# A change to a kernel

A Trainium2 kernel in raw Bass. Each change is traced through the code before it is run; then its result is given, and at the end why.

## The inputs

From the reference program:

~~~python
kernel_name = 'mk_perceiver_d2_seqx_r8_e2c65c'
~~~

The reference program's inputs, by name, type and shape:

~~~text
x: float32 [4, 128, 128]
ctx_1024: float32 [4, 2048, 128]
L0_xattn_Wq: float32 [128, 128]
L0_xattn_bq: float32 [128]
L0_xattn_Wk: float32 [128, 128]
L0_xattn_bk: float32 [128]
L0_xattn_Wv: float32 [128, 128]
L0_xattn_bv: float32 [128]
L0_xattn_Wo: float32 [128, 128]
L0_xattn_bo: float32 [128]
L0_attn_W_in: float32 [128, 512]
L0_attn_conv_w: float32 [256, 1, 4]
L0_attn_conv_b: float32 [256]
L0_attn_W_x: float32 [256, 40]
L0_attn_W_dt: float32 [8, 256]
L0_attn_b_dt: float32 [256]
L0_attn_A_log: float32 [256, 16]
L0_attn_D: float32 [256]
L0_attn_W_out: float32 [256, 128]
L0_ffn_w_gate: float32 [512, 128]
L0_ffn_w_up: float32 [512, 128]
L0_ffn_w_down: float32 [128, 512]
L1_xattn_Wg: float32 [128, 128]
L1_xattn_bg: float32 [128]
L1_xattn_Wo: float32 [128, 128]
L1_xattn_bo: float32 [128]
L1_attn_w_qkv: float32 [384, 128]
L1_attn_w_proj: float32 [128, 128]
L1_attn_b_proj: float32 [128]
L1_attn_rel_bias_table: float32 [32, 16]
L1_ffn_W1: float32 [512, 128]
L1_ffn_b1: float32 [512]
L1_ffn_W2: float32 [128, 512]
L1_ffn_b2: float32 [128]
~~~

## The kernel

This version passes the check below. Parts that the changes do not touch are left out, as marked.

~~~python
from contextlib import ExitStack
import concourse.bass as bass
from concourse import mybir
ALU = mybir.AluOpType
ACT = mybir.ActivationFunctionType
F32 = mybir.dt.float32
BF16 = mybir.dt.bfloat16
AX = mybir.AxisListType.X
P = 128
NB = 4
D = 128
T = NB * P
NH, HD = 16, 8
HG = 4
NG = NH // HG
# ... lines 16 to 33 left out
EARLY = [("x", T), ("ident", P), ("wqT", D), ("wkT", D), ("wvT", D)]
COLS = [("bq", 1), ("bk", 1), ("bv", 1), ("head_mask", HG), ("conv_b", DH), ("b_dt", DH), ("d_skip", DH),
        ("a_log", DH * NS), ("b1", IC), ("bg", 1), ("one_hot", BC), ("woT", D), ("head_rows", D)]
LATE = [("w_in", 4 * P), ("w_x", DH * DBC), ("w_dt", DH * P), ("w_out", DH * D), ("w_gateT", INNER),
        ("w_upT", INNER), ("w_downT", INNER), ("w1T", INNER), ("w2T", INNER), ("wgT", D), ("wo1", D),
        ("wqkvT", 3 * D), ("w_projT", D), ("bias_table", NH), ("bias_hot", 2 * P)]
ROWS = ["bo0", "bo1", "b_proj", "b2"]
LAG = 2
INVERSE, INVERSE_T, VALUES, SCALE, PROJECT, ADD, RSTD, NORM, TURN = 6, 7, 8, 9, 10, 11, 11, 12, 13
def due(t, stage):
    b = (t - stage) // NG
    return b if (t - stage) % NG == 0 and 0 <= b < NB else None
# ... lines 46 to 52 stand in the diff
              (3, 4, [(3, 0), (5, 0)], (4, 0))]
def places(fields):
    at, out = 0, {}
    for name, width in fields:
        out[name] = (at, at + width)
        at += width
    return out, at
def two_layers(nc, early, cols, late, rows, ctx_T, taps, ctx, out):
    st = ExitStack()
    with st:
# ... lines 63 to 72 left out
        rows_sb = sb("rows_sb", [P, len(ROWS), D])
        def E(name):
            return early_sb[:, ea[name][0]:ea[name][1]]
        def C(name, i=0, n=1):
            return cols_sb[:, co[name][0] + i:co[name][0] + i + n]
        def L(name):
            return late_sb[:, la[name][0]:la[name][1]]
        def row(name):
            return rows_sb[:, ROWS.index(name), :]
        ident = E("ident")
        ctx_T_sb = sb("ctx_T_sb", [P, NB, NC, P])
        ctx_sb = sb("ctx_sb", [P, NB, NC, D])
# ... lines 85 to 88 left out
        X += [sb(f"x{i}", [P, NB, D])[:, :, :] for i in range(1, 7)]
        xb = sb("xb", [P, NB, D])
# ... lines 91 to 94 left out
        xn = sb("xn", [P, NB, D])
        xn_T = sb("xn_T", [P, T])
# ... lines 97 to 102 left out
        k_groups = sb("k_groups", [P, NG, T])
# ... lines 104 to 113 left out
        def turn(branch, shape, dt=F32, at=None):
# ... lines 115 to 118 left out
            at = used.get(branch, 0) if at is None else at
            used[branch] = at + words
            assert used[branch] <= REGION, (branch, used[branch])
            flat = region[:, at:at + words]
# ... lines 123 to 129 left out
        wz = turn("heads", [2, HG, NG, HG, HD], at=used["ssm"])
# ... lines 131 to 143 left out
        state = turn("ssm", [3, T], at=loop_at)
        c_sb = turn("ssm", [2, T])
        read = turn("ssm", [3, T])
        skip = turn("skip", [DH, P], at=loop_at + 12 * T)
# ... lines 148 to 155 left out
        q_heads = turn("heads", [HG, T], at=8960)
# ... lines 157 to 167 left out
        q_rnd = turn("swiglu", [NB, D])
        xq = sb("xq", [P, NB, D], BF16)
# ... lines 170 to 189 left out
        p2 = turn("gated", [2, 4, 512])
# ... lines 191 to 206 left out
        bank = [st.enter_context(nc.psum_tensor(f"bank{i}", [P, 512], F32)) for i in range(8)]
        def spread_bank(n):
            return 1 if n == 1 else 0
        def drives_before(k):
            return k - DH * sum(n < k // DH for n in BY_PE)
        def spreads_before(n):
            return n - sum(m < n for m in BY_PE)
        def late_proj(b):
            return bank[b - 2][:, 0:P]
# ... lines 216 to 223 stand in the diff
            return bank[4 if v == 0 and i == 1 else 6]
        def v_tok_at(v):
            return bank[6 if v else 4][:, 2 * P:3 * P]
        names = """taps_in early_in cols_in late_in rows_in bias_out bias_in stored consts ones_set eps_set act_step dve_step
            pool_step w_red w_diag w_all w_scaled w_quant bias_vec bias_sb ln_mv ln_rstd xn xnT xnT_sb x_ready
            xb_ready q_ps q_heads wz kv_ps k_first k_sb vT_sb v_tok_ps v_ps v_sb scores neg_max probs probs_T_ps
            probs_T_sb pv inv_sum invT_ps invT_sb spread_ps o_sb attn proj gates_ps conv_ps w_tap u gate_sb dbc_ps
            bc_hi bc_parts dt_sb dt_ps sp_abs sp_exp dt_base delta delta_rest du du_rest read_last skip a_neg pads k_pads b_ps c_ps c_sb
            decay drive drive_pe b_tok_ps b_tok duT duT_sb du_B state read y y2 out_ps q_mul q_rnd h_mul h_rnd xq q_gate xqT xqT_sb gate_ps up_ps silu
            hid hq hqT hqT_sb down g_ps g_sb g_scores c_gate_ps c_gate row_max shift p2 p2T p2T_sb mix mix_sb
            fin ext ext_ps ext_row rng z_inv z_out xnT_all xq8 hid_ps hid_sb h_round h_clip h_q h_q_last down8""".split()
        S = {n: sem("s_" + n) for n in names}
# ... lines 236 to 238 left out
        def done(ins, name):
            return ins.then_inc(S[name], 1)
        block = st.enter_context(nc.Block())
        @block.sync
        def _(sp_):
# ... lines 244 to 246 left out
            sp_.dma_start(cols_sb[:, :], cols).then_inc(S["cols_in"], 16)
            for b in range(1, NB):
                sp_.dma_start(ctx_T_sb[:, b, :, :], ctx_T[b]).then_inc(ctx_T_in[b], 16)
            sp_.dma_start(rows_sb[:, :, :].rearrange("p r d -> p (r d)"),
                          rows.partition_broadcast(P)).then_inc(S["rows_in"], 16)
# ... lines 252 to 260 left out
            sp_.wait_ge(S["x_ready"], 3 * NB)
            by_query = bass.AP(bias_dram, P - 1, [[REL + 1, P], [P * (REL + 2), NH], [1, P]])
            sp_.dma_start(rel_bias[:, :, :], by_query).then_inc(S["bias_in"], 16)
            for b in (0, 2):
                sp_.wait_ge(S["x_ready"], 5 * NB + b + 1)
# ... lines 266 to 268 left out
        def _(pool):
# ... lines 270 to 284 left out
            def add_bias(i, name):
                pool.wait_ge(S["rows_in"], 16)
                if i:
                    pool.wait_ge(S["x_ready"], NB * i)
                else:
                    pool.wait_ge(S["early_in"], 16)
                done(pool.tensor_tensor(xb[:, :, :], X[i], row(name)[:, None, :].to_broadcast([P, NB, D]), ALU.add),
# ... lines 292 to 295 left out
            for j in range(CONV):
                done(pool.tensor_tensor(w_tap[:, j, :], L("w_in")[:, 0:DH * P], w_tap[:, j, :], ALU.mult), "w_tap")
            pool.wait_ge(S["w_scaled"], 1)
            def quantise_weight(i):
# ... lines 300 to 302 left out
                link(pool.tensor_scalar(w_tmp[:, :], L(w_names[i]), w_inv[:, i:i + 1], ROUND, ALU.mult, ALU.add))
# ... lines 304 to 326 left out
        def _(act):
# ... lines 328 to 332 left out
            def rsqrt_var(i, b):
                act.wait_ge(S["ln_mv"], NB * i + b + 1)
                link(act.activation(lnv[:, b:b + 1], mv[:, b, 1:2], ACT.Ln, bias=eps_col[:, :]))
                done(act.activation(rstd[:, b:b + 1], lnv[:, b:b + 1], ACT.Exp, scale=-0.5), "ln_rstd")
            def copy_xn_T(n, b):
                act.wait_ge(S["xnT"], NB * n + b + 1)
                dst = xn_pad[:, b, CONV - 1:] if n == 1 else xn_T[:, b * P:b * P + P]
                if n == 1:
                    act.wait_ge(S["pads"], 2)
                done(act.activation(dst, turned_xn(n, b), ACT.Copy), "xnT_sb")
            def keys(v):
                act.wait_ge(S["kv_ps"], 2 * v + 2 if v else 1)
                act.wait_ge(S["k_pads"], 1)
                for g in range(NG):
                    rows = slice(32 * g, 32 * g + 32)
                    ins = act.activation(k_groups[rows, g, v * P:v * P + P], bank[6][rows, 0:P], ACT.Identity,
                                         bias=C("bk")[rows, :])
# ... lines 350 to 352 left out
            def values(v):
                act.wait_ge(S["kv_ps"], 2 * v + 2)
                done(act.activation(v_T[:, :], kv_bank(v, 1)[:, P:2 * P], ACT.Identity, bias=C("bv")), "vT_sb")
            def channel_inputs(i):
                b0, b1, conv_at, _ = SSM_GROUPS[i]
                n = (b1 - b0) * P
                for hf in range(DH):
                    shared = conv_at[0][0] == conv_at[1][0]
                    act.wait_ge(S["conv_ps"], DH * i + (DH if shared else hf + 1))
                    at, col = conv_at[hf]
                    done(act.activation(u[:, hf, b0 * P:b1 * P], bank[at][:, col:col + n], ACT.Silu,
                                        bias=C("conv_b", hf)), "u")
            def gates(i):
                b0, b1, _, (gate_bank, at) = SSM_GROUPS[i]
                n = (b1 - b0) * P
                act.wait_ge(S["gates_ps"], i + 1)
                done(act.activation(gate[:, :, b0 * P:b1 * P],
                                    bank[gate_bank][:, at:at + DH * n].rearrange("p (h t) -> p h t", h=DH),
                                    ACT.Silu), "gate_sb")
            def heads_out(v):
                act.wait_ge(S["pv"], v + 1)
                if v >= 1:
# ... lines 375 to 384 stand in the diff
                    if ph == 0 and t % NG == 3 and t // NG + 1 < NB:
                        keys(t // NG + 1)
                    if t < 4 * NB:
                        w = ph * 16 + t
                        v, g = w // NG, t % NG
                        act.wait_ge(S["neg_max"], w + 1)
                        if w >= 4:
                            act.wait_ge(S["probs_T_ps"], w - 3)
# ... lines 393 to 402 left out
                        values(0)
                    if ph == 0 and t % NG == 3 and t // NG + 1 < NB:
                        values(t // NG + 1)
                    if due(t, VALUES) is not None:
                        heads_out(ph * NB + due(t, VALUES))
                    if due(t, RSTD) is not None:
                        rsqrt_var(1 if ph == 0 else 5, due(t, RSTD))
                        if ph == 0 and due(t, RSTD) == NB - 1:
# ... lines 411 to 420 stand in the diff
            rsqrt_var(0, 0)
            rsqrt_var(0, 1)
            copy_xn_T(0, 0)
            rsqrt_var(0, 2)
            copy_xn_T(0, 1)
            rsqrt_var(0, 3)
            act.wait_ge(S["cols_in"], 16)
            keys(0)
            copy_xn_T(0, 2)
            copy_xn_T(0, 3)
            done(act.activation(one_hot_b[:, :], C("one_hot", 0, BC), ACT.Copy), "consts")
            done(act.activation(ident_b[:, :], ident, ACT.Copy), "consts")
            done(act.activation(ident_255[:, :], ident[0:2 * IC, 0:2 * IC], ACT.Copy, scale=INV255), "consts")
            a_rates = a_neg[:, :, :].rearrange("p a n -> p (a n)")
            link(act.activation(a_rates, C("a_log", 0, DH * NS), ACT.Exp))
            done(act.activation(a_rates, a_rates, ACT.Copy, scale=-1.0), "a_neg")
# ... lines 437 to 443 left out
            for hf in range(DH):
                done(act.activation(skip[:, hf, :], ident, ACT.Copy, scale=C("d_skip", hf)), "skip")
            act.wait_ge(S["dbc_ps"], 1)
            done(act.activation(dt_low[96:96 + DTR, :], bank[6][96:96 + DTR, :], ACT.Copy), "dt_sb")
            done(act.activation(bc_parts[:, :], bank[6][0:3 * BC, :], ACT.Copy), "bc_hi")
            act.preload_act_table_set("natural_log_exp_and_others")
            for hf in range(DH):
                act.wait_ge(S["dt_ps"], hf + 1)
                done(act.activation(sp[:, hf, 0, :], bank[4 + hf][:, :], ACT.Abs, bias=C("b_dt", hf)), "sp_abs")
# ... lines 453 to 456 left out
            def copy_c(n):
# ... lines 458 to 460 left out
                done(act.activation(c_sb[:, n % 2, :], bank[2][:, :], ACT.Copy), "c_sb")
            def copy_du_T(hf):
                act.wait_ge(S["duT"], hf + 1)
                done(act.activation(du_T[:, :, hf, :], bank[1][:, :].rearrange("p (b c) -> p b c", b=NB), ACT.Copy),
                     "duT_sb")
            def scale_du(n):
                i = BY_PE.index(n)
# ... lines 468 to 472 left out
                for b in range(NB):
                    ins = act.activation(du_B[:, b].rearrange("p h c -> p (h c)"), du_T[:, b].rearrange("p h c -> p (h c)"),
                                         ACT.Copy, scale=b_tok[:, b, n:n + 1])
                done(ins, "du_B")
            act.wait_ge(S["a_neg"], 1)
            for k in range(NS * DH):
# ... lines 479 to 488 left out
                if k == 0:
                    copy_c(0)
                    act.wait_ge(S["b_tok_ps"], 1)
                    done(act.activation(b_tok[:, :, :].rearrange("p b n -> p (b n)"), bank[5][:, 0:NB * NS], ACT.Copy),
# ... lines 493 to 497 left out
            for b in range(NB):
                rsqrt_var(2, b)
# ... lines 500 to 504 left out
            def copy_xq_T(b):
                act.wait_ge(S["xqT"], b + 1)
                done(act.activation(xq_T[:, b * P:b * P + P], turned_xq(b), ACT.Copy), "xqT_sb")
# ... lines 508 to 515 left out
            def copy_hq_T(b):
                act.wait_ge(S["hqT"], b + 1)
                done(act.activation(hq_T[:, b].rearrange("p c t -> p (c t)"),
                                    bank[5 + b % 2][:, 0:256].bitcast(BF16), ACT.Copy), "hqT_sb")
# ... lines 520 to 536 left out
            def copy_g(b):
                act.wait_ge(S["g_ps"], b + 1)
                done(act.activation(g_T[:, b * P:b * P + P], bank[4 + b % 2][:, b * P:b * P + P], ACT.Copy),
                     "g_sb")
            rsqrt_var(3, 0)
            rsqrt_var(3, 1)
            copy_xn_T(2, 0)
            rsqrt_var(3, 2)
            copy_g(0)
            rsqrt_var(3, 3)
            copy_xn_T(2, 1)
            copy_xn_T(2, 2)
            copy_xn_T(2, 3)
# ... lines 550 to 552 left out
            def copy_mix(b):
                act.wait_ge(S["mix"], 4 * (b + 1))
                if b >= 2:
                    act.wait_ge(S["fin"], b - 1)
                done(act.activation(mix_T[:, b % 2, :], bank[6][:, (b % 2) * P:(b % 2) * P + P], ACT.Copy), "mix_sb")
            for b in range(NB):
                act.wait_ge(S["shift"], b + 1)
                for g in range(4):
                    if g == 1 and b >= 1:
                        copy_mix(b - 1)
                    if b >= 2:
# ... lines 564 to 575 stand in the diff
            heads_out(2 * NB - 1)
            rsqrt_var(5, 2)
            rsqrt_var(5, 3)
            act.preload_act_table_set("gelu_and_others")
            for b in (2, 3):
                act.wait_ge(S["xn"], 5 * NB + b + 1)
                done(act.activation(X[5][:, b, :], late_proj(b), ACT.Copy), "x_ready")
            act.wait_ge(S["z_out"], 1)
            for c in range(IC):
                act.wait_ge(S["hid_ps"], c + 1)
                done(act.activation(h_T[:, c, :], bank[c][:, :], ACT.Gelu, scale=zs[:, 0, 5:6],
                                    bias=C("b1", c)), "hid_sb")
# ... lines 588 to 593 left out
            for b in (1, 3):
                act.wait_ge(S["x_ready"], 5 * NB + b + 1)
                act.dma_start(out[b], X[6][:, b, :]).then_inc(S["stored"], 16)
        @block.vector
        def _(dve):
# ... lines 599 to 609 left out
            def moments(i, b):
                if i:
                    dve.wait_ge(S["x_ready"], NB * (i - 1) + b + 1)
                link(dve.bn_stats(stats[:, b, :], X[i][:, b, :]))
                done(dve.bn_aggr(mv[:, b, :], stats[:, b, :]), "ln_mv")
            def normed(i, b):
                dve.wait_ge(S["ln_rstd"], NB * i + b + 1)
                done(dve.tensor_scalar(xn[:, b, :], X[i][:, b, :], mv[:, b, 0:1], rstd[:, b:b + 1],
                                       ALU.subtract, ALU.mult), "xn")
# ... lines 619 to 626 left out
            def reduce_weight(i):
                dve.wait_ge(S["late_in"], 16)
                done(dve.tensor_reduce(w_red[:, i:i + 1], L(w_names[i]), AX, ALU.add if i < 3 else ALU.max,
                                       apply_absolute_value=True), "w_red")
            def weight_sums():
                dve.wait_ge(S["bias_vec"], 1)
                done(dve.tensor_copy(bias_vec[:, :], bank[6][0:NH, 2 * P:4 * P]), "bias_sb")
                link(dve.tensor_reduce(w_pair[:, :], bank[6][0:2, P:2 * P], AX, ALU.max))
                link(dve.tensor_scalar(w_scale[:, 0:3], bank[6][:, 0:3], 1.0 / (INNER * D), 1e-5, ALU.mult, ALU.max))
                done(dve.tensor_scalar(w_diag[:, :], ident[0:2, 0:2], w_pair[:, 0:1], None, ALU.mult), "w_diag")
            def weight_inverses():
                dve.wait_ge(S["w_all"], 1)
# ... lines 639 to 645 stand in the diff
                    if ph == 0:
# ... lines 647 to 653 stand in the diff
                dve.wait_ge(S["probs_T_ps"], w + 1)
                if w // NG >= 2:
                    dve.wait_ge(S["pv"], w // NG - 1)
                done(dve.tensor_copy(probs_T[:, w % (2 * NG)].rearrange("p h k -> p (h k)"),
                                     bank[3 + w % 2][:, :]), "probs_T_sb")
            def scaled(v):
                dve.wait_ge(S["o_sb"], v + 1)
                dve.wait_ge(S["spread_ps"], v + 1)
# ... lines 662 to 678 left out
            def attention(ph):
                i_out = 1 if ph == 0 else 5
                for t in range(STEPS[ph]):
                    if t < 4 * NB:
# ... lines 683 to 690 left out
                            if w >= 4:
                                dve.wait_ge(S["probs"], w - 3)
                            done(dve.tensor_reduce(neg_max[:, w % 4, :], src, AX, ALU.max, negate=True), "neg_max")
                        else:
                            dve.wait_ge(S["bias_in"], 16)
                            dve.wait_ge(S["probs"], w - 2)
                            for j in range(HG):
                                ins = dve.tensor_tensor_reduce(neg_biased[:, t % 3, j, :], src[:, j, :],
# ... lines 699 to 705 stand in the diff
                        dve.wait_ge(S["v_ps"], 1)
# ... lines 707 to 712 stand in the diff
                        scaled(ph * NB + due(t, SCALE))
                    if due(t, ADD) is not None:
                        b = due(t, ADD)
                        v = ph * NB + b
                        dve.wait_ge(S["proj"], v + 1)
                        dve.wait_ge(S["xb_ready"], 1 if ph == 0 else 3)
                        done(dve.tensor_tensor(X[i_out][:, b, :], bank[5][:, 2 * P:3 * P], xb[:, b, :], ALU.add),
                             "x_ready")
                        moments(i_out, b)
                    if due(t, NORM) is not None:
                        normed(i_out, due(t, NORM))
# ... lines 724 to 748 left out
            def affine_bounds(i, w):
                z = zs[:, i, :]
                at = mark(dve.tensor_scalar(z[:, 7:8], rng[:, i, 1:2], z[:, 1:2], 255.0, ALU.mult, ALU.mult))
                done(dve.tensor_tensor(z[:, 5:6], z[:, 0:1], w_scale[:, w:w + 1], ALU.mult), "z_out")
                after(at)
# ... lines 754 to 760 left out
            done(dve.memset(k_groups[:, :, :].rearrange("p g k -> p (g k)"), 0.0), "k_pads")
            dve.wait_ge(S["early_in"], 16)
            moments(0, 0)
            moments(0, 1)
            normed(0, 0)
            moments(0, 2)
            normed(0, 1)
            moments(0, 3)
            queries(0, 0)
            normed(0, 2)
            normed(0, 3)
# ... lines 772 to 777 left out
            for hf in range(DH):
                dve.wait_ge(S["sp_abs"], hf + 1)
                ins = dve.tensor_scalar(du[:, hf, :], bank[4 + hf][:, :], C("b_dt", hf), 0.0, ALU.add, ALU.max)
# ... lines 781 to 797 left out
            for k in range(NS * DH):
# ... lines 799 to 804 left out
                if k // DH in BY_PE:
                    dve.wait_ge(S["drive_pe"], DH * BY_PE.index(k // DH) + k % DH + 1)
# ... lines 807 to 823 left out
            for b in range(NB):
                dve.wait_ge(S["out_ps"], b + 1)
                done(dve.tensor_tensor(X[2][:, b, :], bank[b][:, 0:P], X[1][:, b, :], ALU.add), "x_ready")
                moments(2, b)
            def token_steps(src, size, step, inv, mul, pair, ready, between=()):
                cols = slice(2 * pair, 2 * pair + 2)
                between = list(between) + [None] * 3
                at = mark(dve.tensor_reduce(size[:, cols], src[:, cols, :], AX, ALU.max, apply_absolute_value=True))
                if between[0]:
                    between[0]()
                after(at)
                at = mark(dve.tensor_scalar(step[:, cols], size[:, cols], 1e-5, None, ALU.max))
                if between[1]:
                    between[1]()
                after(at)
                at = mark(dve.reciprocal(inv[:, cols], step[:, cols]))
                if between[2]:
                    between[2]()
                after(at)
                done(dve.tensor_scalar(mul[:, cols], inv[:, cols], 127.0, None, ALU.mult), ready)
            normed(2, 0)
            normed(2, 1)
            dve.wait_ge(S["xn"], 2 * NB + 2)
            token_steps(xn, q_abs, q_step, q_inv, q_mul, 0, "q_mul",
                        [lambda: normed(2, 2), lambda: normed(2, 3)])
# ... lines 849 to 874 left out
            for b in range(NB):
                dve.wait_ge(S["down"], b + 1)
                done(dve.scalar_tensor_tensor(X[3][:, b, :], bank[7 if b % 2 else 0][:, 0:D], h_out[:, b:b + 1],
                                              X[2][:, b, :], ALU.mult, ALU.add), "x_ready")
                moments(3, b)
                if b:
                    normed(3, b - 1)
            normed(3, NB - 1)
# ... lines 883 to 890 left out
            def finish_gated(b):
                dve.wait_ge(S["p2"], 4 * b + 4)
                link(dve.tensor_reduce(sums[:, b:b + 1], part_sum[:, b, :], AX, ALU.add))
                link(dve.reciprocal(inv[:, b:b + 1], sums[:, b:b + 1]))
                dve.wait_ge(S["fin"], b + 1)
                dve.wait_ge(S["xb_ready"], 2)
                done(dve.scalar_tensor_tensor(X[4][:, b, :], bank[7][:, 128 + (b % 2) * P:256 + (b % 2) * P],
                                              inv[:, b:b + 1], xb[:, b, :], ALU.mult, ALU.add), "x_ready")
# ... lines 899 to 902 left out
            dve.wait_ge(S["c_gate"], 1)
            shifts(0)
            for b in range(NB):
                for g in range(4):
                    w = 4 * b + g
                    dve.wait_ge(S["p2T"], w + 1)
                    if w >= 4:
                        dve.wait_ge(S["mix"], w - 3)
# ... lines 911 to 927 stand in the diff
                link(dve.bn_stats(stats[:, b, :], late_proj(b)))
                done(dve.bn_aggr(mv[:, b, :], stats[:, b, :]), "ln_mv")
            def late_normed(b):
                dve.wait_ge(S["ln_rstd"], 5 * NB + b + 1)
                done(dve.tensor_scalar(xn[:, b, :], late_proj(b), mv[:, b, 0:1], rstd[:, b:b + 1],
                                       ALU.subtract, ALU.mult), "xn")
            turned_probs(8 * NB - 2)
            inverse(2 * NB - 1)
            normed(5, 1)
# ... lines 937 to 984 left out
            for b in range(NB):
                dve.wait_ge(S["down8"], b + 1)
                done(dve.scalar_tensor_tensor(X[6][:, b, :], bank[3 + b][:, 0:D], zs[:, 1, 5:6], xb[:, b, :],
                                              ALU.mult, ALU.add), "x_ready")
        @block.tensor
        def _(pe):
            def mm(dst, lhsT, rhs, start=True, stop=True):
                return pe.matmul(dst, lhsT, rhs, start=start, stop=stop)
# ... lines 993 to 999 stand in the diff
                    else:
                        pe.wait_ge(S["w_scaled"], 1)
                        pe.wait_ge(S["xnT_sb"], NB * n + b)
                elif b >= 2:
                    pe.wait_ge(S["xnT_sb"], NB * n + b - 1)
                if n == 0 and b == 0:
                    pe.wait_ge(S["wz"], HG)
                done(pe.transpose(turned_xn(n, b), xn[:, b, :], ident), "xnT")
            def keep_warm(n, at):
                for _ in range(n):
                    mm(bank[at][:, 0:2 * P], ones[:, :].bitcast(BF16)[:, 0:P], ones[:, :].bitcast(BF16))
            def keys_values(v, i):
# ... lines 1012 to 1015 left out
                for j in range(HG):
                    pe.wait_ge(ctx_T_rest_in if v == 0 and j >= HG // 2 else ctx_T_in[v], 16)
                    for g in range(NG):
                        ins = mm(kv_bank(v, i)[32 * g:32 * g + 32, i * P:i * P + P],
                                 wz[:, i, j, g].rearrange("p k d -> p (k d)"),
                                 ctx_T_sb[:, v, NG * j + g, :], j == 0, j == HG - 1)
                done(ins, "kv_ps")
# ... lines 1023 to 1026 left out
            def weight_sums():
# ... lines 1028 to 1031 left out
                mm(bank[6][:, 0:3], ones[:, :], w_red[:, 0:3])
                pe.transpose(bank[6][0:2, P:2 * P], w_red[:, 3:5], ident)
                done(mm(bank[6][0:NH, 2 * P:4 * P], L("bias_table")[0:NBUCKET, :], L("bias_hot")[0:NBUCKET, :]), "bias_vec")
            def spread_maxima():
                pe.wait_ge(S["w_diag"], 1)
                done(mm(bank[6][:, 8:10], ones[0:2, :], w_diag[:, :]), "w_all")
            def channels(i, part):
                b0, b1, conv_at, (gate_bank, at) = SSM_GROUPS[i]
                n = (b1 - b0) * P
                pe.wait_ge(S["xnT_sb"], NB + b1)
                if part == "gates":
                    for hf in range(DH):
                        ins = mm(bank[gate_bank][:, at + hf * n:at + hf * n + n],
                                 L("w_in")[:, (DH + hf) * P:(DH + hf + 1) * P], xn_pad[:, b0:b1, CONV - 1:])
# ... lines 1046 to 1049 left out
                for j in range(CONV):
                    ins = mm(bank[conv_bank][:, col:col + n], w_tap[:, j, part * P:part * P + P],
                             xn_pad[:, b0:b1, j:j + P], j == 0, j == CONV - 1)
                done(ins, "conv_ps")
            def self_queries_keys(b0, b1):
                cols = slice(b0 * P, b1 * P)
                pe.wait_ge(S["xnT_sb"], 3 * NB + b1)
                if b0:
                    pe.wait_ge(S["q_heads"], NB + b0)
# ... lines 1059 to 1064 stand in the diff
                    ins = mm(bank[7][:, b * P:b * P + P], xn_T[:, b * P:b * P + P], L("wqkvT")[:, 2 * D:3 * D])
                done(ins, "v_ps")
            def turn_probs(w):
                pe.wait_ge(S["probs"], w + 1)
                if w >= 2:
                    pe.wait_ge(S["probs_T_sb"], w - 1)
                if w == 1:
                    pe.wait_ge(S["v_sb"], 1)
                for j in range(HG):
                    ins = pe.transpose(bank[3 + w % 2][:, j * P:j * P + P], probs[:, w % 4, j, :], ident)
                done(ins, "probs_T_ps")
            def turn_inverse(ph, b):
# ... lines 1077 to 1084 left out
                if ph == 0 and b >= 2:
                    pe.wait_ge(S["xnT_sb"], NB + 1)
                done(pe.transpose(sums_bank(v)[0:NH, 0:P], inv_sum[:, v % 2, :], ident), "invT_ps")
            def heads(ph, b):
# ... lines 1089 to 1091 left out
                pe.wait_ge(S["q_heads"], (ph + 1) * NB)
                if v == 2 * NB - 1:
                    pe.wait_ge(S["o_sb"], v)
                elif b >= 1:
                    pe.wait_ge(S["x_ready"], (0 if ph == 0 else 4 * NB) + b)
                for j in range(HG):
                    for g in range(NG):
                        ins = mm(bank[5][32 * g:32 * g + 32, 0:P],
# ... lines 1100 to 1102 left out
            def spread_inverse(ph, b):
                v = ph * NB + b
                pe.wait_ge(S["invT_sb"], v + 1)
                done(mm(sums_bank(v)[:, P:2 * P], C("head_rows", 0, D)[0:NH, :], inv_T[:, :]), "spread_ps")
            def attention(ph):
                w_o = C("woT", 0, D) if ph == 0 else L("w_projT")
                for t in range(STEPS[ph]):
                    if t < 4 * NB:
                        b, g = t // NG, t % NG
                        if ph == 0 and t < NG - 1:
                            pe.wait_ge(S["k_first"], t + 1)
# ... lines 1114 to 1125 stand in the diff
                        pe.wait_ge(S["wz"], 2 * HG)
                        keys_values(0, 1)
                    if ph == 0 and t == 1:
                        pe.wait_ge(S["xnT_sb"], NB)
                        done(mm(bank[5][:, P:T], E("wqT"), xn_T[:, P:T]), "q_ps")
                    if ph == 0 and t % NG in (1, 2) and t // NG + 1 < NB:
                        keys_values(t // NG + 1, t % NG - 1)
                    if 0 <= t - LAG < 4 * NB:
# ... lines 1134 to 1138 left out
                    if due(t, INVERSE_T) is not None:
                        turn_inverse(ph, due(t, INVERSE_T))
                    if due(t, VALUES) is not None:
                        heads(ph, due(t, VALUES))
                        spread_inverse(ph, due(t, VALUES))
                    if ph == 0 and due(t, TURN) is not None:
                        turn_xn(1, 1, due(t, TURN))
                    if ph == 0:
# ... lines 1147 to 1155 stand in the diff
                        v = ph * NB + due(t, PROJECT)
                        pe.wait_ge(S["attn"], v + 1)
                        done(mm(bank[5][:, 2 * P:3 * P], attn_T[:, v % 2, :], w_o), "proj")
                    if ph == 0 and t == WEIGHTS + 5:
                        weight_sums()
                    if ph == 0 and t == WEIGHTS + 6:
                        spread_maxima()
            pe.wait_ge(S["ones_set"], 1)
# ... lines 1164 to 1166 left out
            turn_xn(0, 0, 0)
            turn_xn(0, 0, 1)
            pe.wait_ge(S["xnT_sb"], 1)
            done(mm(bank[5][:, 0:P], E("wqT"), xn_T[:, 0:P]), "q_ps")
# ... lines 1171 to 1174 left out
            for i, (b0, b1, _, _) in enumerate(SSM_GROUPS):
                cols = slice(b0 * P, b1 * P)
                for hf in range(DH):
                    pe.wait_ge(S["u"], DH * i + hf + 1)
                    ins = mm(bank[6][0:DBC, cols], L("w_x")[:, hf * DBC:(hf + 1) * DBC], u[:, hf, cols],
# ... lines 1180 to 1182 left out
            for hf in range(DH):
                done(mm(bank[4 + hf][:, :], L("w_dt")[96:96 + DTR, hf * P:hf * P + P], dt_low[96:96 + DTR, :]), "dt_ps")
# ... lines 1185 to 1187 left out
            def spread_b(n):
# ... lines 1189 to 1194 left out
                if n not in BY_PE:
                    done(mm(bank[spread_bank(n)][:, :], one_hot_b[0:3 * BC, n:n + 1].to_broadcast([3 * BC, P]),
                            bc_parts[:, :]), "b_ps")
            def spread_c(n):
                if n >= 1:
                    pe.wait_ge(S["c_sb"], n)
                done(mm(bank[2][:, :], one_hot_b[0:3 * BC, NS + n:NS + n + 1].to_broadcast([3 * BC, P]),
                        bc_parts[:, :]), "c_ps")
            def tokens_of_b():
                pe.wait_ge(S["dt_base"], 1)
                for b in range(NB):
                    for hf in range(DH):
                        ins = mm(bank[5][:, b * NS:b * NS + NS], u[:, hf, b * P:b * P + P],
                                 L("w_x")[:, hf * DBC:hf * DBC + NS], hf == 0, hf == DH - 1)
# ... lines 1209 to 1217 left out
            def drive(k):
                n, hf = k // DH, k % DH
                pe.wait_ge(S["du_B"], BY_PE.index(n) + 1)
# ... lines 1221 to 1230 left out
            for hf in range(DH):
                mm(bank[6 + hf][:, :], skip[:, hf, :], u[:, hf, :], True, False)
            for k in range(NS * DH):
# ... lines 1234 to 1248 left out
                done(mm(bank[6 + hf][:, :], ident, read[:, k % 3, :], False, n == NS - 1), "y")
            for hf in range(DH):
                pe.wait_ge(S["y2"], hf + 1)
                for b in range(NB):
                    ins = mm(bank[b][:, 0:P], y2[:, hf, b * P:b * P + P],
                             L("w_out")[:, hf * D:hf * D + D], hf == 0, hf == DH - 1)
# ... lines 1255 to 1261 left out
            def gate_up(b):
# ... lines 1263 to 1266 left out
                done(mm(bank[1 + b % 2][:, :], xq_T[:, b * P:b * P + P], wq[0][:, :]), "gate_ps")
                if b >= 2:
                    pe.wait_ge(S["hid"], b - 1)
                done(mm(bank[3 + b % 2][:, :], xq_T[:, b * P:b * P + P], wq[1][:, :]), "up_ps")
# ... lines 1271 to 1278 left out
            def down(b):
                pe.wait_ge(S["w_quant"], 3)
                pe.wait_ge(S["hqT_sb"], b + 1)
                if b >= 2:
                    pe.wait_ge(S["x_ready"], 2 * NB + b - 1)
                for c in range(IC):
                    ins = mm(bank[7 if b % 2 else 0][:, 0:D], hq_T[:, b, c, :], wq[2][:, c * P:c * P + P],
# ... lines 1286 to 1306 left out
            def gated_queries(b):
                pe.wait_ge(S["xnT_sb"], 2 * NB + b + 1)
                if b >= 2:
                    pe.wait_ge(S["g_sb"], b - 1)
                done(mm(bank[4 + b % 2][:, b * P:b * P + P], L("wgT"), xn_T[:, b * P:b * P + P]), "g_ps")
            def gated_scores(b, g):
                if b >= 1:
                    pe.wait_ge(S["p2"], 4 * (b - 1) + g + 1)
                done(mm(bank[g][:, :], g_T[:, b * P:b * P + P],
                        ctx_T_sb[:, b, 4 * g:4 * g + 4, :].rearrange("p c k -> p (c k)")), "g_scores")
            def mix(b, g):
                w = 4 * b + g
                pe.wait_ge(ctx_in[b], 16)
                pe.wait_ge(S["p2T_sb"], w + 1)
                if g == 0 and b >= 1:
                    pe.wait_ge(S["mix_sb"], b)
                for c in range(4):
                    ins = mm(bank[6][:, (b % 2) * P:(b % 2) * P + P], ctx_sb[:, b, HG * c + g, :], p2_T[:, w % 4, c, :],
                             g == 0 and c == 0, g == 3 and c == 3)
                done(ins, "mix")
            def project_mix(b):
                pe.wait_ge(S["mix_sb"], b + 1)
                if b >= 1:
                    pe.wait_ge(S["x_ready"], 3 * NB + b)
                else:
                    pe.wait_ge(S["c_gate"], 1)
                done(mm(bank[7][:, 128 + (b % 2) * P:256 + (b % 2) * P], mix_T[:, b % 2, :], L("wo1")), "fin")
            turn_xn(3, 2, 0)
            gated_queries(0)
            pe.wait_ge(S["g_sb"], 1)
            pe.wait_ge(S["x_ready"], 2 * NB + 3)
            for g in range(4):
                gated_scores(0, g)
                if g == 1:
                    for b in range(1, NB):
                        turn_xn(3, 2, b)
            pe.wait_ge(S["xnT_sb"], 3 * NB)
            for b in range(NB):
                ins = mm(bank[7][:, b:b + 1], xn_T[:, b * P:b * P + P], C("bg"))
# ... lines 1346 to 1349 left out
            for b in range(NB):
                for g in range(4):
                    w = 4 * b + g
                    pe.wait_ge(S["p2"], w + 1)
                    if w >= 2:
                        pe.wait_ge(S["p2T_sb"], w - 1)
                    for c in range(4):
                        ins = pe.transpose(bank[4 + w % 2][:, c * P:c * P + P], p2[:, b % 2, g, c * P:c * P + P], ident)
                    done(ins, "p2T")
                    if b + 1 < NB:
                        gated_scores(b + 1, g)
                    if g >= 2:
# ... lines 1362 to 1373 stand in the diff
                pe.wait_ge(S["xb_ready"], 3)
                pe.wait_ge(S["neg_max"], 8 * NB)
                mm(late_proj(b), ident, xb[:, b, :], True, False)
                pe.wait_ge(S["attn"], v + 1)
                done(mm(late_proj(b), attn_T[:, v % 2, :], L("w_projT"), False, True), "proj")
            def turn_last_xn(b):
                pe.wait_ge(S["xn"], 5 * NB + b + 1)
                ins = pe.transpose(bank[6][:, b * P:b * P + P], xn[:, b, :], ident)
                if b == NB - 1:
                    done(ins, "xnT_all")
            def extremes(i):
# ... lines 1385 to 1388 left out
                done(mm(bank[7][:, 256:256 + 2 * IC], ext_row[:, i:i + 1].to_broadcast([2 * IC, P]), ident_255[:, :]),
# ... lines 1390 to 1404 left out
            pe.wait_ge(S["x_ready"], 5 * NB)
            pe.wait_ge(S["w_quant"], 5)
            for c in range(IC):
                done(mm(bank[c][:, :], wq[3][:, c * P:c * P + P], xq_T[:, :]), "hid_ps")
            extremes(1)
            for i, c in enumerate((0, 1, IC - 1, 2)):
# ... lines 1411 to 1414 left out
                for b in range(NB):
                    ins = mm(bank[3 + b][:, 0:D], h_q[:, c, b * P:b * P + P], wq[4][:, c * P:c * P + P],
# ... lines 1417 to 1431 left out
def packed(inputs):
    import numpy as np
    a = {k: np.asarray(v) for k, v in inputs.items()}
    def rows_of(m, at=0):
        out = np.zeros((P, m.shape[1]), np.float32)
        out[at:at + m.shape[0]] = m
# ... lines 1438 to 1442 left out
    head_mask = np.zeros((P, HG), np.float32)
    one_hot = np.zeros((P, BC), np.float32)
    for p in range(P):
        head_mask[p, p // HD % HG] = HD ** -0.5
        if p < 3 * BC:
            one_hot[p, p % BC] = 1.0
    head_rows = np.zeros((P, D), np.float32)
# ... lines 1450 to 1455 left out
    cols = {"bq": col(a["L0_xattn_bq"]), "bk": col(a["L0_xattn_bk"]), "bv": col(a["L0_xattn_bv"]), "head_mask": head_mask,
# ... lines 1457 to 1460 left out
    late = {"w_in": a["L0_attn_W_in"], "w_x": by_chunk(w_x), "w_dt": rows_of(a["L0_attn_W_dt"], 96),
            "w_out": by_chunk(a["L0_attn_W_out"]), "w_gateT": a["L0_ffn_w_gate"].T, "w_upT": a["L0_ffn_w_up"].T,
            "w_downT": by_chunk(a["L0_ffn_w_down"].T), "w1T": a["L1_ffn_W1"].T, "w2T": by_chunk(a["L1_ffn_W2"].T),
            "wgT": a["L1_xattn_Wg"].T, "wo1": a["L1_xattn_Wo"], "wqkvT": a["L1_attn_w_qkv"].T,
            "w_projT": a["L1_attn_w_proj"].T, "bias_table": rows_of(a["L1_attn_rel_bias_table"]), "bias_hot": buckets()}
    rows = [a[n] for n in ("L0_xattn_bo", "L1_xattn_bo", "L1_attn_b_proj", "L1_ffn_b2")]
    context = a["ctx_1024"]
    return {
        "early": np.ascontiguousarray(np.concatenate([early[n] for n, _ in EARLY], 1)),
        "cols": np.ascontiguousarray(np.concatenate([cols[n] for n, _ in COLS], 1)),
        "late": np.ascontiguousarray(np.concatenate([late[n] for n, _ in LATE], 1)),
        "rows": np.ascontiguousarray(np.concatenate(rows)),
        "ctx_T": np.ascontiguousarray(context.reshape(NB, P, NG, HG, D).transpose(0, 4, 3, 2, 1).reshape(NB, D, NC, P)),
# ... lines 1474 to 1476 left out
def kernel(**inputs):
# ... lines 1478 to 1482 left out
    out = nc.dram_tensor("out", (NB, P, D), F32, kind="ExternalOutput").ap()
# ... lines 1484 to 1486 left out
~~~

## The check

Each version is built for the chip and then run in the instruction-level simulator with its race detector on. The run must end, and the outputs must be finite and agree with the reference within bounds. A version can fail by a data race, a semaphore race, a deadlock, NaN or inf, wrong values, a read of memory that it has not written, or a refusal by the build. The simulator fills memory that was never written with NaN and refuses most reads of bytes that still belong to an earlier tile. The race detector takes semaphore waits and drains, with what follows from them, as order. Queue order serves between TensorE's matmuls and transposes, except in the row-tile case below; on another engine it does not order a compute instruction's write after an earlier compute instruction's read, whatever the distance. It also counts as data races, when nothing orders them, two engines on one PSUM bank and 32-partition quadrant, reads included; two matmuls from different row tiles of one tiling mode into one bank and quadrant; and two Pool instructions in which different Q7 cores both read or both write the same 16 partitions, the cores being counted from each operand's start partition. A wait on an engine's compute instruction covers its earlier compute instructions. Most reads of SBUF or PSUM bytes last written under another tensor's name are refused, padding included.

## Change 1, to the kernel above

~~~diff
--- before.py
+++ after.py
@@ -46,7 +46,7 @@
 STEPS = NG * (NB - 1) + TURN + 1, 4 * NB
 BY_PE = tuple(range(5, NS, 2))
 WEIGHTS = 9
-LAST_TURN, LAST_QK = 2, 6
+LAST_TURN, LAST_QK = 3, 5
 CHANNELS = {17: [(0, 0)], 18: [(0, 1)], 23: [(0, "gates"), (1, "gates")], 25: [(1, 0), (1, 1)]}
 FILLS = {"early_in": 20, "bc_parts": 16, "hidden": 12, "hidden_rest": 12, "swiglu_out": 4}
 SSM_GROUPS = [(0, 2, [(0, 0), (0, 2 * P)], (1, 0)), (2, 3, [(2, 0), (2, P)], (2, 2 * P)),
@@ -216,8 +216,12 @@
         def sums_bank(v):
             return bank[2 if v == 2 * NB - 1 else 7]
         def turned_xn(n, b):
-            at = bank[[7 - b % 2 * 4, 6 if b else 7, 5 + b % 2, 7 if b == 3 else b][n]]
+            at = bank[[7 - b % 2 * 4, 6 if b else 7, 5 + b % 2, 7 if b >= 2 else 0][n]]
             return at[:, 3 * P:4 * P] if n == 1 else at[:, b * P:b * P + P]
+        def self_query_at(b):
+            return bank[5][:, b * P:b * P + P] if b else bank[1][:, 0:P]
+        def self_key_at(b):
+            return bank[6][:, b * P:b * P + P] if b else bank[2][:, 0:P]
         def turned_xq(b):
             return bank[0 if b % 2 else 7][:, 0:P // 2].bitcast(BF16)
         def kv_bank(v, i):
@@ -375,10 +379,10 @@
                     act.wait_ge(S["attn"], v)
                 done(act.activation(o_T[:, :], bank[5][:, 0:P], ACT.Copy), "o_sb")
             def self_keys(b):
-                act.wait_ge(S["kv_ps"], 2 * NB + 1 + b // (NB - 1))
+                act.wait_ge(S["kv_ps"], 2 * NB + 1 + min(b, 2))
                 for g in range(NG):
                     rows = slice(32 * g, 32 * g + 32)
-                    ins = act.activation(k_groups[rows, g, b * P:b * P + P], bank[6][rows, b * P:b * P + P], ACT.Copy)
+                    ins = act.activation(k_groups[rows, g, b * P:b * P + P], self_key_at(b)[rows, :], ACT.Copy)
                 done(ins, "k_sb")
             def attention(ph):
                 for t in range(STEPS[ph]):
@@ -411,10 +415,16 @@
                             act.preload_act_table_set("silu_and_others")
                     if ph == 0 and due(t, TURN) is not None:
                         copy_xn_T(1, due(t, TURN))
-                    if ph == 1 and t in (1, 4, LAST_QK + 1):
-                        self_keys((1, 4, LAST_QK + 1).index(t) + 1)
+                    if ph == 1 and t == 0:
+                        copy_mix(NB - 1)
+                        rsqrt_var(4, NB - 2)
+                    if ph == 1 and t == 1:
+                        rsqrt_var(4, NB - 1)
+                    if ph == 1 and t in (2, LAST_QK + 1, LAST_QK + 2):
+                        self_keys((2, LAST_QK + 1, LAST_QK + 2).index(t) + 1)
                     if ph == 1 and t == LAST_TURN:
-                        copy_xn_T(3, NB - 1)
+                        copy_xn_T(3, 2)
+                        copy_xn_T(3, 3)
             act.preload_act_table_set("natural_log_exp_and_others")
             act.wait_ge(S["early_in"], 16)
             act.wait_ge(S["eps_set"], 1)
@@ -564,12 +574,10 @@
                         act.wait_ge(S["p2T"], 4 * (b - 2) + g + 1)
                     done(act.activation(p2[:, b % 2, g, :], bank[g][:, :], ACT.Exp, bias=shift[:, b:b + 1],
                                         accum_out=part_sum[:, b, g:g + 1]), "p2")
-                if b >= 1:
+                    if b == NB - 1 and g in (1, 2):
+                        copy_xn_T(3, g - 1)
+                if 1 <= b < NB - 1:
                     rsqrt_var(4, b - 1)
-            copy_mix(NB - 1)
-            for b in range(NB - 1):
-                copy_xn_T(3, b)
-            rsqrt_var(4, NB - 1)
             self_keys(0)
             attention(1)
             heads_out(2 * NB - 2)
@@ -639,7 +647,7 @@
                 link(dve.tensor_scalar(w_scale[:, 3:5], bank[6][:, 8:10], INV127, 1e-8, ALU.mult, ALU.max))
                 done(dve.reciprocal(w_inv[:, :], w_scale[:, :]), "w_scaled")
             def queries(ph, b):
-                dve.wait_ge(S["q_ps"], (2 if b else 1) if ph == 0 else 3 + b // (NB - 1))
+                dve.wait_ge(S["q_ps"], (2 if b else 1) if ph == 0 else 3 + min(b, 2))
                 dve.wait_ge(S["cols_in"], 16)
                 cols = slice(b * P, b * P + P)
                 for j in range(HG):
@@ -647,7 +655,7 @@
                         ins = dve.tensor_scalar(q_heads[:, j, cols], bank[5][:, cols], C("bq"), C("head_mask", j),
                                                 ALU.add, ALU.mult)
                     else:
-                        ins = dve.tensor_scalar(q_heads[:, j, cols], bank[5][:, cols], C("head_mask", j), None,
+                        ins = dve.tensor_scalar(q_heads[:, j, cols], self_query_at(b), C("head_mask", j), None,
                                                 ALU.mult)
                 done(ins, "q_heads")
             def turned_probs(w):
@@ -699,7 +707,7 @@
                                                                rel_bias[:, HG * g + j, :], -1.0, HIGHEST,
                                                                ALU.add, ALU.min, neg_max[:, w % 4, j:j + 1])
                             done(ins, "neg_max")
-                    query_steps = (2, 3, 4) if ph == 0 else (1, 3, LAST_QK + 1)
+                    query_steps = (2, 3, 4) if ph == 0 else (2, LAST_QK + 1, LAST_QK + 2)
                     if t in query_steps:
                         queries(ph, query_steps.index(t) + 1)
                     if ph == 1 and t in (LAST_TURN + 2, LAST_TURN + 3):
@@ -707,6 +715,15 @@
                         for b in range(2):
                             b += 2 * (t - LAST_TURN - 2)
                             done(place_values(b, bank[7][:, b * P:b * P + P]), "v_sb")
+                    if ph == 1 and t == 0:
+                        finish_gated(NB - 2)
+                        moments(4, NB - 2)
+                    if ph == 1 and t == 1:
+                        normed(4, NB - 2)
+                        finish_gated(NB - 1)
+                        moments(4, NB - 1)
+                    if ph == 1 and t == 2:
+                        normed(4, NB - 1)
                     if 0 <= t - LAG < 4 * NB:
                         turned_probs(ph * 16 + t - LAG)
                     if due(t, SCALE) is not None:
@@ -911,17 +928,15 @@
                     done(dve.tensor_copy(p2_T[:, w % 4].rearrange("p c q -> p (c q)"), bank[4 + w % 2][:, :]), "p2T_sb")
                     if b + 1 < NB:
                         maximum(b + 1, g)
-                    if g == 2 and b >= 1:
+                    if g == 2 and 1 <= b < NB - 1:
                         finish_gated(b - 1)
                         moments(4, b - 1)
+                    if b == NB - 1 and g == 1:
+                        queries(1, 0)
                 if b + 1 < NB:
                     shifts(b + 1)
-                if b >= 1:
+                if 1 <= b < NB - 1:
                     normed(4, b - 1)
-            finish_gated(NB - 1)
-            moments(4, NB - 1)
-            queries(1, 0)
-            normed(4, NB - 1)
             attention(1)
             def late_moments(b):
                 dve.wait_ge(S["proj"], NB + b + 1)
@@ -993,7 +1008,10 @@
             def turn_xn(i, n, b):
                 pe.wait_ge(S["xn"], NB * i + b + 1)
                 if n == 3:
-                    pe.wait_ge(S["p2"] if b < 3 else S["x_ready"], 4 * NB)
+                    if b >= 2:
+                        pe.wait_ge(S["x_ready"], 4 * NB)
+                    else:
+                        pe.wait_ge(S["p2"], 4 * (NB - 1) + 1)
                 elif n == 1:
                     if b == 0:
                         pe.wait_ge(S["attn"], 2)
@@ -1059,6 +1077,13 @@
                     pe.wait_ge(S["k_sb"], NB + b0)
                 done(mm(bank[5][:, cols], L("wqkvT")[:, 0:D], xn_T[:, cols]), "q_ps")
                 done(mm(bank[6][:, cols], L("wqkvT")[:, D:2 * D], xn_T[:, cols]), "kv_ps")
+            def self_first_query():
+                pe.wait_ge(S["xnT_sb"], 3 * NB + 1)
+                pe.wait_ge(S["p2"], 4 * NB - 2)
+                done(mm(self_query_at(0), L("wqkvT")[:, 0:D], xn_T[:, 0:P]), "q_ps")
+            def self_first_key():
+                pe.wait_ge(S["p2"], 4 * NB - 1)
+                done(mm(self_key_at(0), L("wqkvT")[:, D:2 * D], xn_T[:, 0:P]), "kv_ps")
             def self_values():
                 pe.wait_ge(S["xnT_sb"], 4 * NB)
                 for b in range(NB):
@@ -1114,12 +1139,20 @@
                         else:
                             pe.wait_ge(S["k_sb"], ph * NB + b + 1)
                         pe.wait_ge(S["q_heads"], ph * NB + b + 1)
+                        if ph == 1 and t == 0:
+                            pe.wait_ge(S["xnT_sb"], 3 * NB + 2)
                         if t >= 3:
                             pe.wait_ge(S["probs" if ph == 0 else "neg_max"], ph * 16 + t - 2)
                         for j in range(HG):
                             ins = mm(bank[t % 3][:, j * P:j * P + P],
                                      q_heads[:, j, b * P:b * P + P], k_groups[:, g, b * P:b * P + P])
                         done(ins, "scores")
+                    if ph == 1 and t == 0:
+                        mix(NB - 1, 2)
+                        mix(NB - 1, 3)
+                    if ph == 1 and t == 1:
+                        project_mix(NB - 1)
+                        self_queries_keys(1, 2)
                     if ph == 0 and t == 0:
                         turn_xn(0, 0, 2)
                         turn_xn(0, 0, 3)
@@ -1147,9 +1180,10 @@
                         for group, part in CHANNELS.get(t, ()):
                             channels(group, part)
                     if ph == 1 and t == LAST_TURN:
-                        turn_xn(4, 3, NB - 1)
+                        turn_xn(4, 3, 2)
+                        turn_xn(4, 3, 3)
                     if ph == 1 and t == LAST_QK:
-                        self_queries_keys(NB - 1, NB)
+                        self_queries_keys(2, NB)
                     if ph == 1 and t == LAST_TURN + 1:
                         self_values()
                     if due(t, PROJECT) is not None:
@@ -1362,12 +1396,16 @@
                         mix(b, g - 2)
                     if g == 1 and b >= 1:
                         project_mix(b - 1)
-                mix(b, 2)
-                mix(b, 3)
-            for b in range(NB - 1):
-                turn_xn(4, 3, b)
-            project_mix(NB - 1)
-            self_queries_keys(0, NB - 1)
+                    if b == NB - 1 and g == 0:
+                        turn_xn(4, 3, 0)
+                        turn_xn(4, 3, 1)
+                    if b == NB - 1 and g == 1:
+                        self_first_query()
+                    if b == NB - 1 and g == 2:
+                        self_first_key()
+                if b < NB - 1:
+                    mix(b, 2)
+                    mix(b, 3)
             attention(1)
             def late_project(b):
                 v = NB + b
~~~

### Trace

1. Hunks in order.
- `LAST_TURN, LAST_QK = 3, 5`: steps of attention(1).
- `turned_xn`: for n=3, b=0 and 1 go to bank 0 (columns 0:128, 128:256), b=2 and 3 to bank 7 (256:384, 384:512). New `self_query_at` (bank 1 or 5) and `self_key_at` (bank 2 or 6).
- ACT `self_keys`: `kv_ps` count becomes 9+min(b,2); source is `self_key_at`.
- ACT attention: `copy_mix(3)` and `rsqrt_var(4,2)` at t=0, `rsqrt_var(4,3)` at t=1, keys at t=2,6,7, `copy_xn_T(3,2)` and `(3,3)` at t=3.
- ACT gated loop: `copy_xn_T(3,0)` and `(3,1)` after p2 of (3,1) and (3,2); tail removed.
- DVE `queries`: `q_ps` 3+min(b,2), source `self_query_at`; queries at t=2,6,7; finish_gated, moments and normed of b=2,3 move into t=0..2; `queries(1,0)` moves to b=3, g=1.
- PE `turn_xn`: new waits for n=3. New `self_first_query` and `self_first_key`. Mixes, `project_mix(3)` and the later turns move into attention(1).

2. Counts. `q_ps`: phase 0 gives 2; then `self_first_query` 3, `self_queries_keys(1, 2)` 4, `(2, NB)` 5. `queries` waits for 3, 4, 5, 5. `kv_ps` is 8 before phase 1, then 9, 10, 11; `self_keys` waits for 9, 10, 11, 11. Both sequences agree.

3. Could the gated loop hang at b=3?
- PE at g=0 issues p2T 13, then `turn_xn(4, 3, 0)` and `(4, 3, 1)` with `xn` >= 17 and 18 and `p2` >= 13. DVE gives `normed(4,0)` after b=1 and `normed(4,1)` after b=2. ACT gives `rsqrt_var(4,1)` after b=2. All come before b=3.
- At g=1 `project_mix(2)` needs `mix_sb` 3, from ACT's `copy_mix(2)` just before p2(3,1); that needs `mix` 12, issued at the end of PE's b=2. It also needs `x_ready` 14, from `finish_gated(1)` at DVE b=2.
- `self_first_query` needs `xnT_sb` 13, which ACT gives after p2(3,1), and `p2` 14. DVE's `queries(1,0)` at g=1 follows its p2T_sb 14.
- `self_first_key` needs `p2` 15. PE at w=15 needs `p2T_sb` 14, already given. No cycle appears.

4. Could attention(1) hang in its first steps?
- t=0: PE needs `q_heads` 5, `k_sb` 5 and `xnT_sb` 14; ACT's `self_keys(0)` precedes its attention. PE then runs `mix(3,2)` and `mix(3,3)` on `p2T_sb` 15 and 16. DVE does neg_max 17, then `finish_gated(2)` with `fin` 3. ACT copies mix 3.
- t=1: `project_mix(3)` needs `mix_sb` 4 and `x_ready` 15, both from t=0. DVE then runs `finish_gated(3)` and moments; ACT runs `rsqrt_var(4,3)`.
- t=2: DVE takes `queries(1,1)` on `q_ps` 4 and `normed(4,3)`; ACT takes `self_keys(1)` on `kv_ps` 10.
- t=3: turns 2 and 3 need `xn` 19 and 20 and `x_ready` 16. t=4: scores of b=1 need `q_heads` 6 and `k_sb` 6. t=5 issues block 2 and 3; their queries and keys come at t=6 and 7, before scores at t=8. This closes without a cycle.

5. Bank 0 against its old users. `turn_xn(4, 3, 0)` overwrites scores (3,0). `pe.wait_ge(S["p2"], 4 * (NB - 1) + 1)` is 13, so ACT's read of bank 0 is complete, and that p2 waited for `shift` 4, after the maxima. Closed for old data.

6. Bank 0 between the two new turns. Is ACT's read of turn 0 ordered against PE's write of turn 1? PE issues
`turn_xn(4, 3, 0)`
`turn_xn(4, 3, 1)`
back to back. Turn 0 raises `xnT` to 13, turn 1 to 14. ACT's `copy_xn_T(3, 0)` waits `act.wait_ge(S["xnT"], NB * n + b + 1)`, which is 13, and reads bank 0 columns 0:128 on all partitions. Turn 1 writes bank 0 columns 128:256 on all partitions. The PSUM page of the Trainium skill states that a TensorE write and a ScalarE read in one bank and quadrant collide even at disjoint columns.
- PE side: in `turn_xn` the n=3 branch waits only for `p2` 13 when b=1, plus `xn` 18. The branch `elif b >= 2:` that waits on `xnT_sb` is not reached for n=3. So turn 1 waits for no ACT copy.
- ACT side: before `copy_xn_T(3,0)`, ACT has waited for `shift` 4, `mix` 12 and `fin` 1 in `copy_mix(2)`, and `p2T` 4*(3-2)+1+1 = 6. `mix` 12 comes from PE's b=2 iteration, before turn 1. None implies `xnT` 14.
Nothing orders the pair in either direction: a collision by the check's rule.

7. The same question in bank 7. At t=3 PE issues
`turn_xn(4, 3, 2)`
`turn_xn(4, 3, 3)`.
Turn 2 writes 256:384, turn 3 writes 384:512 of bank 7. ACT's `copy_xn_T(3,2)` needs `xnT` 15 and reads bank 7. Turn 3 waits for `xn` 20 and `x_ready` 16, both available from DVE by t=2, and for no `xnT_sb`. ACT's waits before it at t=3 concern neg_max and earlier steps, of which the printed ones say nothing of turn 3. ACT can start as soon as turn 2 completes, exactly when turn 3 writes. This pair is unordered too, and close in time.

8. Was such sharing guarded before? Old n=3 used banks 0, 1, 2 and 7, one per block, so a missing `xnT_sb` wait was harmless. For n=0 and n=2 blocks alternate banks and `b >= 2` waits for the copy of two blocks ago. For n=1, where blocks share bank 6, `pe.wait_ge(S["xnT_sb"], NB * n + b)` waits for the previous copy. The new n=3 layout shares a bank with no equivalent wait.

9. Remaining banks. Query 0 in bank 1 waits `p2` 14, key 0 in bank 2 waits `p2` 15, each after the scores are read. Scores t=1 in bank 1 and t=2 in bank 2 follow `q_heads` 5 and `k_sb` 5. Block 1 queries in bank 5 and keys in bank 6 follow `p2T_sb` 16 and `mix_sb` 4. Turns 2 and 3 in bank 7 follow `x_ready` 16, so finish_gated has read it. These close.

10. Operands: every new matmul writes PSUM fp32 within one bank, 128 columns; readers are ACT and DVE with one PSUM input. `xn_T` blocks 0 and 1 are written under that name before `self_first_query` and `self_queries_keys(1, 2)` (`xnT_sb` 13, 14). No build refusal or unwritten read shows.

11. Weighing: no cycle and no illegal operand is found. The unordered bank 0 pair of step 6 comes first, with bank 7 of step 7 behind it. Neither depends on an unseen value. The forecast is a data race through a PSUM bank shared by PE's second turn and ACT's copy of the first.

Verdict before the run: it fails with a data race (chance of passing: 5 in 100).

### Result

The version failed with a data race.

~~~text
PsumBankConflict: PSUM bank conflict (core 0): Activation READ(bank0) and the earlier PE WRITE(bank0) both use PSUM bank 0, partitions 0-31, and nothing orders them: the earlier instruction is PE instruction #760 and engine Activation is only synchronized with PE instructions through #759.
Prior Instruction I-3279 :  PE Matmult wait:S[s_p2]>=13 out=[dt.float32@bank0_set+128:[[512, 128], [1, 128]]] in=[dt.float32@early_sb_set+512:[[1024, 128], [1, 128]], dt.float32@xn_set+128:[[512, 128], [1, 128]]] start_tensor_calc=True stop_tensor_calc=True is_transpose=True tile_size=(128, 128) tile_position=(0, 0)  update:S[s_xnT]++1
Current Instruction I-787 : ACT Activation wait:S[s_xnT]>=13 out=[dt.float32@xn_T_set:[[512, 128], [1, 128]]] in=[dt.float32@bank0_set:[[512, 128], [1, 128]], 0, 1, 0] func=ActivationFunctionType.Copy  update:S[s_xnT_sb]++1
~~~

## Trying a fix

Steps 6 and 7 found it. ACT's `s_xnT` >= 13 covers PE only through #759, while PE #760, the transpose with `s_p2` >= 13, writes `bank0_set+128`, turn 1. The repair here makes each copy count both turns of its bank; waiting in `copy_xn_T` covers banks 0 and 7 together.

~~~diff
--- before.py
+++ after.py
@@ -340,5 +340,5 @@
                 done(act.activation(rstd[:, b:b + 1], lnv[:, b:b + 1], ACT.Exp, scale=-0.5), "ln_rstd")
             def copy_xn_T(n, b):
-                act.wait_ge(S["xnT"], NB * n + b + 1)
+                act.wait_ge(S["xnT"], NB * n + (b // 2 * 2 + 2 if n == 3 else b + 1))
                 dst = xn_pad[:, b, CONV - 1:] if n == 1 else xn_T[:, b * P:b * P + P]
                 if n == 1:
~~~

The n=3 copies now wait for `xnT` 14, 14, 16 and 16, so neither bank is read before its second transpose completes. Those turns wait on `xn`, `p2` and `x_ready`, none of which needs the delayed copies, so no cycle appears. Counts of increments stay unchanged. The remaining risk is a hidden race in `region`: `queries(1, 0)` and the first probs now run while gated work is unfinished, and several tile placements are unprinted. Chance of passing: 66 in 100.

The patched version passed the check.

The pass confirms that counting both turns cures the reported pair; the raised wait for bank 7 was not tested alone, and the patched version was not run on a chip. It gives up the overlap of a bank's first copy with its second turn. The forecast's "none of which needs the delayed copies" is false: `x_ready` 16 needs PE past its t=0 wait for `xnT_sb` 14, so the copies of blocks 0 and 1. No cycle follows.

## Why change 1 failed

The deciding rule, in the check and on the PSUM page of the Trainium skill, goes by bank and 32-partition quadrant, so disjoint columns do not help. Before the change n=3 put its four blocks in banks 0, 1, 2 and 7, so no copy shared a bank with another block's turn.

On a chip, overlap of the TensorE write and the ScalarE read raises `PSUM_COLLISION` and can corrupt the read. Overlap is possible, as the second transpose directly follows the first and nothing orders it against the copy. Not run on a chip.

The trace in hindsight. The forecast was right, by the real cause. Step 6 decided it: it named the exact pair and found no order either way. One detail is false, without effect: step 10 gives every new matmul 128 columns, but `self_queries_keys(2, NB)` writes 256 at once, columns 256:512 of bank 5 and of bank 6, still within one bank each. Step 8 is loose: of the n=1 blocks only 1 to 3 share bank 6, and block 0 goes to bank 7. Step 6's claim that no earlier ACT wait implies 14 rests on ACT's gated loop, which the kernel and the diff together print in full; the message confirms it. Step 7's bank 7 pair is not in the message, which stops at the first conflict; the patched version lacks that fault, through its wait for `xnT` 16. The no-deadlock findings of steps 3 and 4 are supported by the pass of the patched version, which only raises the counts that ACT's copies of blocks 0 and 2 wait for.

To carry over. When a change packs several TensorE outputs into one PSUM bank and quadrant, check for each read by another engine that every write there is ordered before it or after it: either the reader waits for the write, or the write waits for the read. Disjoint columns give no protection.
